# Wavelet token gating, attention and an MLP block over sixteen images

A Trainium2 kernel in raw Bass, and a series of changes to it. Each change is traced through the code, then its result is given.

The kernel walks a software pipeline of slots: each engine runs `body(slot)` for every slot, and `OFF` and `TOFF` give the slot in which an image or an image pair reaches a stage. Slots before 48 and from 96 on are unrolled with static numbers; those between run in a `Fori` loop of sixteen slots a turn. PSUM holds `ps_a` (scores by query), `ps_b` (scores by key), `ps_o` (attention output) and `ps_g`, whose two banks are shared in turn by the stages listed in `GENERAL`. `W_GROUPS`, `W2_SLOT` and `WARM_UP` place the one-time weight scaling, the conversion of the second MLP weight and some unused matmuls into fixed slots. Engines are ordered by semaphores, most of them counted per image, head or pair; `wait_bank` finds the `GENERAL` stage that used a `ps_g` bank before the named stage and waits for the semaphore that says it was emptied.

## The inputs

The reference program's inputs, by name, type and shape:

~~~text
x: float32 [16, 256, 256, 1]
L0_tok_Wa: float32 [1024, 1]
L0_tok_ba: float32 [1]
L0_tok_Wd1: float32 [3072, 3]
L0_tok_bd1: float32 [3]
L0_tok_Wd2: float32 [12288, 3]
L0_tok_bd2: float32 [3]
L0_tok_Wd3: float32 [49152, 3]
L0_tok_bd3: float32 [3]
L0_attn_Wq: float32 [256, 256]
L0_attn_bq: float32 [256]
L0_attn_Wk: float32 [256, 256]
L0_attn_bk: float32 [256]
L0_attn_Wv: float32 [256, 256]
L0_attn_bv: float32 [256]
L0_ffn_w1: float32 [1024, 256]
L0_ffn_b1: float32 [1024]
L0_ffn_w2: float32 [256, 1024]
L0_ffn_b2: float32 [256]
~~~

## The kernel

This version passes the check below. Parts that the changes do not touch are left out, as marked.

~~~python
from contextlib import ExitStack
import concourse.bass as bass
from concourse import mybir
ALU = mybir.AluOpType
ACT = mybir.ActivationFunctionType
AX_X = mybir.AxisListType.X
F32 = mybir.dt.float32
BF16 = mybir.dt.bfloat16
FP16 = mybir.dt.float16
FP8 = mybir.dt.float8e4
I32 = mybir.dt.int32
P = 128
IMAGES = 16
PAIRS = IMAGES // 2
TOK = 256
E = 256
HEADS = 16
HD = E // HEADS
W = 64
HID = 4 * E
EPS = 1e-5
BIG = 3.0e38
PARTS = ((0, 0), (0, 1), (0, 2), (1, 0), (1, 1), (2, 0))
KROWS = HD * len(PARTS)
VW = HD + 1
XC = 8 * 128
D1, D2, D3, DA = 0, 768, 960, 1008
OFF = dict(load_h=-6, ln1_stats=-4, ln1_rstd=-3, ln1_norm=-2, n1_hi=-2, n1_lo=-1, tr1=0, qt=1, q_rest=3, q_mid=4,
           q_low=5, put_q=6, kt=3, k_rest=5, k_mid=6, k_low=7, put_k=8, get0=8, get1=12, sa=12, v=12, v_again=13, max0=16, mt0=18,
           max1=20, mt1=22, load_res=22, sb=20, pv=21, ae0=25, ae1=29, res=30, ln2_stats=31, ln2_rstd=32, ln2_norm=33,
           n2_hi=34, n2_lo=35, tr2=36, up0=37, up1=38, up2=39, up3=40, down=42, out_add=45, store=46)
TOFF = dict(x_load=-28, wave_cols=-23, wave_rows=-22, wave_2=-21, wave_3=-20, dot0=-21, dot1=-21, dot2=-18, dots_2=-18,
            dots_3=-17, sums=-17, logits=-16, expo=-15, gates=-15, scale_deep=-14, scale_1=-13, merge_3=-13, merge_2=-12,
            merge_lo=-11, merge_hi=-10, merge_even=-9, merge_odd=-8, h_store=-7)
FIRST_SLOT = min(TOFF.values())
FIRST_ROUND, LAST_ROUND = 3, 6
LAST_SLOT = 8 * (IMAGES - 1) + max(OFF.values())
W_GROUPS = (dict(max=-8, sum=-7, scale=-7, split=-6, matrices=(0, 3)),
            dict(max=20, sum=22, scale=22, split=24, matrices=(3, 4)))
WARM_UP = {20: 12}
W2_SLOT = 27
GENERAL = ((0, 0, "up3", 0), (0, 1, "tr1", 1), (1, 1, "qt", 0), (2, 0, "down", 1), (3, 0, "kt", 0), (4, 0, "tr2", 1),
           (4, 1, "v", 0), (5, 0, "up0", 1), (6, 0, "up1", 0), (7, 0, "up2", 1))
BANK = {name: bank for _, _, name, bank in GENERAL}
HI_LO = ((0, 0), (0, 1), (1, 0))
N_SCALE = 2.0 ** 11
W_TOP = 2.0 ** 14
W_LEAST = 2.0 ** -100
class Image:
    def __init__(self, r, c):
        self.r, self.c = r, c
        self.par = c % 2
        self.static = isinstance(r, int)
    def count(self, per, add=0):
        k = per * self.c + add
        return k if self.static else self.r * (2 * per) + k
    def half(self, per, add=0):
        k = per * (self.c // 2) + add
        return k if self.static else self.r * per + k
    def past(self, n):
        return not self.static or self.c >= n
    def back(self, n):
        return Image(self.r, self.c - n)
class Slot:
    def __init__(self, r, s):
        self.r, self.s = r, s
        self.static = isinstance(r, int)
    def image(self, off):
        c, rest = divmod(self.s - off, 8)
        if rest or (self.static and not 0 <= c < IMAGES):
            return None
        return Image(self.r, c)
    def stage(self, name):
        return self.image(OFF[name])
    def heads(self, name):
        for j in range(8):
            i = self.image(OFF[name] + j)
            if i is not None:
                yield i, j
    def pair(self, name):
        k, rest = divmod(self.s - TOFF[name], 16)
        if rest or (self.static and not 0 <= k < PAIRS):
            return None
        return Pair(self.r, k)
class Pair:
    def __init__(self, r, k):
        self.r, self.k = r, k
        self.static = isinstance(r, int)
    def count(self, per, add=0):
        k = per * self.k + add
        return k if self.static else self.r * per + k
    def index(self):
        return self.k if self.static else self.r + self.k
    def past(self, n):
        return not self.static or self.k >= n
def run_slots(engine, body):
    for s in range(FIRST_SLOT, 16 * FIRST_ROUND):
        body(Slot(0, s))
    with engine.Fori(FIRST_ROUND, LAST_ROUND) as r:
        for s in range(16):
            body(Slot(r, s))
    for s in range(16 * LAST_ROUND, LAST_SLOT + 1):
        body(Slot(0, s))
def build(nc, x, wqkv, w1, w2, wtok, small, rows, consts, bf16_ones, out):
    h_dram = nc.dram_tensor("h_dram", [IMAGES, TOK, E], F32, kind="Internal").ap()
    qk_dram = nc.dram_tensor("qk_dram", [2, 2, 3, E, TOK], BF16, kind="Internal").ap()
    with ExitStack() as ctx:
        def sb(name, shape, dt=F32):
            return ctx.enter_context(nc.sbuf_tensor(name, shape, dt))
        def ps(name, shape):
            return ctx.enter_context(nc.psum_tensor(name, shape, F32))
        def sem(name):
            return ctx.enter_context(nc.semaphore(name))
# ... lines 114 to 156 left out
        def bands(at, rows_):
            n = rows_ * 16 * rows_
            return [det[:, at + b * n:at + (b + 1) * n].rearrange("p (a b) -> p a b", a=rows_) for b in range(3)]
# ... lines 160 to 165 left out
        n1 = sb("n1", [P, 2, E])
        n1_16 = sb("n1_16", [P, 2, 2, E], FP16)
        n1t = sb("n1t", [P, 2, 2, 2, 6 * W], FP16)
        parts = [sb(f"parts_{t}", [P, 3, 2, TOK], BF16) for t in "qk"]
        rest = [sb(f"rest_{t}", [P, 2, TOK]) for t in "qk"]
        stack = [sb(f"stack_{t}", [KROWS + 1, 2, HEADS, TOK], BF16) for t in "qk"]
        vals = sb("vals", [P, 2, HEADS, 4 * VW])
        maxes = sb("maxes", [P, 2, 2, HEADS])
        neg_max = sb("neg_max", [P, 2, 2, HEADS], BF16)
        ghost_in = sb("ghost_in", [P, 2, 2, HEADS])
        ghost = sb("ghost", [P, 2, 2, HEADS])
        neg_max_row = sb("neg_max_row", [8, 2, TOK], BF16)
        probs = sb("probs", [P, 4, 320])
        den = sb("den", [P, 2, 8])
        rden = sb("rden", [P, 2, 8])
        att = sb("att", [P, 2, E])
        res = sb("res", [P, 2, 2, E])
        h2 = sb("h2", [P, 2, 2, E])
        stats2 = sb("stats2", [P, 2, 6])
        mean_var2 = sb("mean_var2", [P, 2, 2])
        var_eps2 = sb("var_eps2", [P, 2])
        rstd2 = sb("rstd2", [P, 2])
        n2 = sb("n2", [P, 2, E])
        n2_16 = sb("n2_16", [P, 2, 2, E], FP16)
        n2t = sb("n2t", [P, 2, 2, TOK], FP16)
        hid_q = sb("hid_q", [P, HID // P, TOK], FP8)
        mlp_q = sb("mlp_q", [P, 2, E], FP16)
        final = sb("final", [P, 2, E])
        ps_a = ps("ps_a", [P, 2, 512])
        ps_b = ps("ps_b", [P, 2, 512])
        ps_o = ps("ps_o", [P, 2, 512])
        ps_g = ps("ps_g", [P, 2, 512])
        row_ps = [ps_o[:, g, 384:512].bitcast(BF16)[0:8, :] for g in range(2)]
        w_sum_ps = ps_g[:, BANK["up3"], 0:4]
        sums_ps = ps_g[:, BANK["up3"], 0:10]
        w_in = sem("w_in")
        tok_w_in = sem("tok_w_in")
        const_in = sem("const_in")
        x_in = sem("x_in")
        h_stored = sem("h_stored")
        h1_in = [sem(f"h1_in{k}") for k in range(2)]
        res_in = [sem(f"res_in{k}") for k in range(2)]
        qk_put = [sem(f"qk_put{k}") for k in range(2)]
        qk_got = [[sem(f"qk_got{g}{k}") for k in range(2)] for g in range(2)]
        row_in = [[sem(f"row_in{g}{k}") for k in range(2)] for g in range(2)]
        stored = sem("stored")
        S = {n: sem(n) for n in (
            "vals_set", "w_ready", "w_abs_in", "w_sum_done", "w_scale_in", "w_hi", "w_lo",
            "cols_split", "waved", "waved_deep", "dotted", "sums_done", "logits_in", "logits_ok", "expo_done", "scaled", "scaled_deep", "merged",
            "stats1", "rstd1_ready", "n1_ready", "tr1_done", "n1t_ready", "qt_done", "kt_done",
            "q_full", "k_full", "q_high", "k_high", "n1_hi", "n1_lo", "n2_hi", "n2_lo", "scale1", "scale2", "q_rest", "k_rest", "q_mid", "k_mid", "q_low", "k_low",
            "v_done", "vals_in", "vals_ready", "sa_done", "max_done", "neg_max_ready", "mt_done", "row_ready", "ghost_ready",
            "sb_done", "exp_done", "pv_done", "att_half", "h2_ready", "stats2_ready", "rstd2_ready", "n2_ready",
            "tr2_done", "n2t_ready", "up_done", "relu_done", "down_done", "mlp_ready", "final_ready", "pool_step", "eps1", "eps2")}
        emptied = {"tr1": ("n1t_ready", 1, 0), "qt": ("q_full", 1, 0), "kt": ("k_full", 1, 0), "v": ("vals_in", 1, 0),
                   "tr2": ("n2t_ready", 1, 0),
                   "up0": ("relu_done", 4, 0), "up1": ("relu_done", 4, 1), "up2": ("relu_done", 4, 2),
                   "up3": ("relu_done", 4, 3), "down": ("mlp_ready", 1, 0)}
        def wait_bank(pe, slot, stage):
            bank = BANK[stage]
            order = [(s, n) for s, _, n, b in GENERAL if b == bank]
            at = [n for _, n in order].index(stage)
            for back in range(1, 60):
                turn, k = divmod(at - back, len(order))
                s8, name = order[k]
                when = slot.s - slot.s % 8 + 8 * turn + s8
                if slot.static and not 0 <= (when - OFF[name]) // 8 < IMAGES:
                    continue
                sem_name, per, add = emptied[name]
                pe.wait_ge(S[sem_name], Slot(slot.r, when).stage(name).count(per, add + 1))
                return
        def wait_all(engine, *waits):
            ready = [(semaphore, value if isinstance(value, int) else engine.to_reg(value)) for semaphore, value in waits]
            for semaphore, value in ready:
                engine.wait_ge(semaphore, value)
        def wavelet(engine, TT, slot, mine):
            def split_rows(lo, hi, dets, apx):
                TT(apx, lo[:, 0::2, :], lo[:, 1::2, :], ALU.add)
                TT(dets[0], lo[:, 0::2, :], lo[:, 1::2, :], ALU.subtract)
                TT(dets[1], hi[:, 0::2, :], hi[:, 1::2, :], ALU.add)
                return TT(dets[2], hi[:, 0::2, :], hi[:, 1::2, :], ALU.subtract)
            def split_cols(src, lo, hi):
                TT(lo, src[:, :, 0::2], src[:, :, 1::2], ALU.add)
                return TT(hi, src[:, :, 0::2], src[:, :, 1::2], ALU.subtract)
            def merge_rows(a, b, dst):
                TT(dst[:, 0::2, :], a, b, ALU.add)
                TT(dst[:, 1::2, :], a, b, ALU.subtract)
            def merge_cols(lo, hi, dst, op, odd):
                TT(dst[:, :, odd::2], lo, hi, op)
            lo2, hi2 = low[:, 0:4, 0:32], high[:, 0:4, 0:32]
            lo3, hi3 = low[:, 0:2, 0:16], high[:, 0:2, 0:16]
            if (p := slot.pair("wave_cols")) is not None and mine(p):
                engine.wait_ge(x_in, p.count(16, 16))
                if p.past(1):
                    engine.wait_ge(S["merged"], p.count(1))
                split_cols(xb[:], low[:], high[:]).then_inc(S["cols_split"], 1)
            if (p := slot.pair("wave_rows")) is not None and mine(p):
                engine.wait_ge(S["cols_split"], p.count(1, 1))
                split_rows(low[:], high[:], det1, apx1[:])
                engine.drain().then_inc(S["waved"], 1)
            if (p := slot.pair("wave_2")) is not None and mine(p):
                split_cols(apx1[:], lo2, hi2)
                engine.drain()
                split_rows(lo2, hi2, det2, apx2[:])
                engine.drain()
            if (p := slot.pair("wave_3")) is not None and mine(p):
                split_cols(apx2[:], lo3, hi3)
                engine.drain()
                split_rows(lo3, hi3, det3, apx3)
                engine.drain().then_inc(S["waved_deep"], 1)
            if (p := slot.pair("merge_3")) is not None and mine(p):
                engine.wait_ge(S["scaled_deep"], p.count(1, 1))
                merge_rows(apx3, det3[0], lo3)
# ... lines 279 to 282 left out
                engine.drain()
            if (p := slot.pair("merge_2")) is not None and mine(p):
                merge_rows(apx2[:], det2[0], lo2)
                merge_rows(det2[1], det2[2], hi2)
# ... lines 287 to 289 left out
                engine.drain()
            if (p := slot.pair("merge_lo")) is not None and mine(p):
                engine.wait_ge(S["scaled"], p.count(1, 1))
                merge_rows(apx1[:], det1[0], low)
            if (p := slot.pair("merge_hi")) is not None and mine(p):
                merge_rows(det1[1], det1[2], high)
                engine.drain()
            if (p := slot.pair("merge_even")) is not None and mine(p):
                if p.past(1):
                    engine.wait_ge(h_stored, p.count(64))
                merge_cols(low[:], high[:], merged, ALU.add, 0)
            if (p := slot.pair("merge_odd")) is not None and mine(p):
                merge_cols(low[:], high[:], merged, ALU.subtract, 1)
                engine.drain().then_inc(S["merged"], 1)
        with nc.Block() as block:
            @block.sync
            def _(sp):
                def load_tokens(dst, image, semaphore):
                    src = h_dram[image.c if image.static else image.r * 2 + image.c]
                    sp.dma_start(dst, src.rearrange("(b p) e -> p b e", p=P)).then_inc(semaphore, 16)
                def weights():
                    sp.dma_start(wtok_sb[:], wtok).then_inc(tok_w_in, 16)
                    sp.dma_start(consts_sb[:], consts).then_inc(const_in, 16)
                    sp.dma_start(small_sb[:], small).then_inc(w_in, 16)
                    sp.dma_start(rows_sb[:], rows).then_inc(const_in, 16)
                    sp.dma_start(wqkv_sb[:], wqkv).then_inc(w_in, 16)
                    for k in range(2):
                        sp.dma_start(stack[1][KROWS:KROWS + 1, k].rearrange("p h t -> p (h t)").bitcast(F32),
                                     bf16_ones[k:k + 1, :]).then_inc(w_in, 16)
                    sp.dma_start(w1_sb[:], w1).then_inc(w_in, 16)
                    sp.dma_start(w2_raw[:], w2).then_inc(w_in, 16)
                def body(slot):
# ... lines 322 to 361 left out
                    if (i := slot.stage("store")) is not None:
                        sp.wait_ge(S["final_ready"], i.count(1, 1))
                        dst = out[i.c if i.static else i.r * 2 + i.c]
                        sp.dma_start(dst, final[:]).then_inc(stored, 16)
                    if (p := slot.pair("x_load")) is not None:
                        if p.past(1):
                            sp.wait_ge(S["cols_split"], p.count(1))
                        sp.dma_start(xb[:], x[p.index()].rearrange("p (a b) -> p a b", a=8)).then_inc(x_in, 16)
                        if p.static and p.k == 0:
                            weights()
                run_slots(sp, body)
# ... lines 373 to 377 left out
            def _(pool):
# ... lines 379 to 382 left out
                def inverse_std(mv, ve, rs, chain, chain2, i, done):
                    nc.gpsimd.tensor_tensor(ve[:], mv[:, :, 1], eps[:], ALU.add).then_inc(chain, 1)
                    pool.wait_ge(chain, i.count(1, 1))
                    nc.gpsimd.tensor_tensor(ve[:], ve[:], minus_half[:], ALU.pow).then_inc(chain2, 1)
                    pool.wait_ge(chain2, i.count(1, 1))
                    nc.gpsimd.tensor_tensor(rs[:], ve[:], n_scale[:], ALU.mult).then_inc(done, 1)
                def body(slot):
# ... lines 390 to 394 left out
                    if (i := slot.stage("ln2_rstd")) is not None:
# ... lines 396 to 398 left out
                        inverse_std(mean_var2, var_eps2, rstd2, S["eps2"], S["scale2"], i, S["rstd2_ready"])
                    for t, name in enumerate("qk"):
                        if (i := slot.stage(f"{name}_low")) is not None:
                            pool.wait_ge(S[f"{name}_mid"], i.count(1, 1))
# ... lines 403 to 414 left out
                    if (i := slot.stage("out_add")) is not None:
# ... lines 416 to 418 left out
                        nc.gpsimd.tensor_tensor(final[:], mlp_q[:], h2[:, i.par], ALU.add).then_inc(S["final_ready"], 1)
                    wavelet(pool, nc.gpsimd.tensor_tensor, slot, lambda p: not (p.static and p.k == 0))
                run_slots(pool, body)
            @block.scalar
            def _(act):
                def body(slot):
                    def wait_up():
                        for n in range(4):
                            if (i := slot.stage(f"up{n}")) is not None:
                                act.wait_ge(S["up_done"], i.count(4, n + 1))
                                if n == 0 and i.past(1):
                                    act.wait_ge(S["down_done"], i.count(1))
                    if (p := slot.pair("expo")) is not None:
                        act.wait_ge(S["logits_ok"], p.count(1, 1))
                        nc.scalar.activation(expo[:], logit[:], ACT.Exp).then_inc(S["expo_done"], 1)
                    def row_out(g):
                        if (i := slot.stage(f"mt{g}")) is not None:
                            act.wait_ge(S["mt_done"], i.count(2, g + 1))
                            if i.past(1):
                                act.wait_ge(row_in[g][1 - i.par], i.back(1).half(16, 16))
                            nc.scalar.activation(neg_max_row[:, g, :], row_ps[g], ACT.Copy).then_inc(S["row_ready"], 1)
# ... lines 440 to 454 left out
                    def exponential(k):
                        for i, j in slot.heads("sb"):
                            h = 2 * j + k
                            act.wait_ge(S["sb_done"], i.count(HEADS, h + 1))
                            if i.past(1) or h >= 4:
                                act.wait_ge(S["pv_done"], i.count(HEADS, h - 3))
                            nc.scalar.activation(probs[:, h % 4, :], ps_b[:, h % 2, 0:320], ACT.Exp).then_inc(S["exp_done"], 1)
# ... lines 462 to 508 left out
                    for n, group in enumerate(W_GROUPS):
                        if slot.static and slot.s == group["split"]:
                            act.wait_ge(S["w_scale_in"], n + 1)
                            for m in range(*group["matrices"]):
                                whole, split = (wqkv_sb[:, m], wqkv_16[:, 0, m]) if m < 3 else (w1_sb[:], w1_16[:, 0])
# ... lines 514 to 517 left out
            def _(dve):
                V = nc.vector
                def weights_max(n, m0, m1):
                    if n == 0:
                        dve.wait_ge(w_in, 96)
                        V.memset(w_abs[:], 0.0)
                        V.memset(ones[:], 1.0)
                        V.tensor_copy(ident_bf[:], ident)
                        V.tensor_copy(ident_16[:], ident)
                        dve.drain()
                    flat = wqkv_sb[:].rearrange("p m k e -> p m (k e)") if n == 0 else w1_sb[:].rearrange("p k e -> p (k e)")
                    V.tensor_reduce(w_abs[:, m0:m1], flat, AX_X, ALU.max, apply_absolute_value=True)
                    dve.drain().then_inc(S["w_abs_in"], 1)
                def weights_scale(n, m0, m1):
                    dve.wait_ge(S["w_sum_done"], n + 1)
                    V.tensor_scalar(w_sum[:, m0:m1], w_sum_ps[:, m0:m1], W_LEAST, None, ALU.max)
                    dve.drain()
                    V.tensor_scalar(w_sum[:, m0:m1].bitcast(I32), w_sum[:, m0:m1].bitcast(I32), 0x7F800000, None,
# ... lines 536 to 541 left out
                    if n == 0:
                        V.tensor_scalar(w_scale[:, 4:5], w_scale[:, 4:5], float(HD) ** -0.5, None, ALU.mult)
                        V.tensor_scalar(bq, bq, float(HD) ** -0.5, None, ALU.mult)
                    dve.drain().then_inc(S["w_scale_in"], 1)
                def weights_lo(n, m0, m1):
                    dve.wait_ge(S["w_hi"], n + 1)
                    for m in range(m0, m1):
                        whole, hi, lo = ((wqkv_sb[:, m], wqkv_16[:, 0, m], wqkv_16[:, 1, m]) if m < 3 else
                                         (w1_sb[:], w1_16[:, 0], w1_16[:, 1]))
                        V.scalar_tensor_tensor(out=lo, in0=whole, scalar=w_scale[:, m:m + 1], in1=hi,
                                               op0=ALU.mult, op1=ALU.subtract)
                    dve.drain().then_inc(S["w_ready"], 1)
                def second_weights():
                    V.tensor_copy(w2_q[:], w2_raw[:], saturate=False)
                    V.tensor_copy(b2_q[:], b2)
                    dve.drain().then_inc(S["w_ready"], 1)
# ... lines 558 to 565 left out
                def body(slot):
                    wavelet(dve, V.tensor_tensor, slot, lambda p: p.static and p.k == 0)
                    def maximum(k):
                        for i, j in slot.heads("sa"):
                            h = 2 * j + k
                            dve.wait_ge(S["sa_done"], i.count(HEADS, h + 1))
                            V.tensor_reduce(maxes[:, i.par, :, h], ps_a[:, h % 2, 0:384].rearrange("p (b k) -> p b k", b=2),
                                            AX_X, ALU.max).then_inc(S["max_done"], 1)
                    maximum(0)
                    if (i := slot.stage("ln1_stats")) is not None:
# ... lines 576 to 589 left out
                    for o in range(3):
                        if (p := slot.pair(f"dot{o}")) is not None:
                            if o == 0:
                                if p.static and p.k == 0:
                                    dve.wait_ge(tok_w_in, 16)
                                dve.wait_ge(S["waved"], p.count(1, 1))
# ... lines 596 to 612 left out
                    if (p := slot.pair("logits")) is not None:
# ... lines 614 to 616 left out
                        l3 = logit[:, 0:9].rearrange("p (l o) -> p l o", l=3)
                        V.tensor_reduce(logit_max[:], l3, AX_X, ALU.max)
                        V.tensor_scalar(logit[:, 9:10], logit[:, 9:10], -1.0, None, ALU.mult)
                        dve.drain()
# ... lines 621 to 645 left out
                    for g in range(2):
                        if (i := slot.stage(f"max{g}")) is not None:
                            hs = slice(8 * g, 8 * g + 8)
                            dve.wait_ge(S["max_done"], i.count(HEADS, 8 * g + 8))
                            if g == 0 and i.past(2):
                                dve.wait_ge(S["mt_done"], i.count(2, -2))
                            for b in range(2):
                                V.tensor_scalar(neg_max[:, i.par, b, hs], maxes[:, i.par, b, hs], floor[:, b:b + 1], -1.0,
                                                ALU.max, ALU.mult)
                            dve.drain()
                            V.tensor_scalar(ghost_in[:, i.par, :, hs], neg_max[:, i.par, :, hs], 0.0, None,
                                            ALU.min).then_inc(S["neg_max_ready"], 1)
                    for g in range(2):
                        if (i := slot.stage(f"ae{g}")) is not None:
                            dve.wait_ge(S["pv_done"], i.count(HEADS, 8 * g + 8))
                            dve.wait_ge(S["ghost_ready"], i.count(1, 1))
                            if g == 0 and i.past(1):
                                dve.wait_ge(S["h2_ready"], i.count(1))
                            o = ps_o[:, g, 0:8 * 2 * VW].rearrange("p (h b d) -> p b h d", h=8, b=2)
# ... lines 665 to 690 left out
                    if (i := slot.stage("down")) is not None:
# ... lines 692 to 694 left out
                        for b in range(2):
                            last = V.tensor_tensor(mlp_q[:, b], ps_g[:, BANK["down"], b * E:(b + 1) * E], b2_q[:], ALU.add)
                        last.then_inc(S["mlp_ready"], 1)
                    maximum(1)
                    for t, name in enumerate("qk"):
                        if (i := slot.stage(f"{name}_rest")) is not None:
                            dve.wait_ge(S[f"{name}_high"], i.count(1, 1))
                            V.tensor_tensor(rest[t][:], rest[t][:], parts[t][:, 0], ALU.subtract).then_inc(S[f"{name}_rest"], 1)
                    if (i := slot.stage("v")) is not None:
# ... lines 704 to 706 left out
                        for b in range(2):
                            last = V.scalar_tensor_tensor(
                                out=vals[:, i.par, :, b * VW:b * VW + HD],
                                in0=ps_g[:, BANK["v"], b * E:(b + 1) * E].rearrange("p (h d) -> p h d", d=HD),
                                scalar=w_scale[:, 6:7], in1=bv.rearrange("p (h d) -> p h d", d=HD), op0=ALU.mult, op1=ALU.add)
                        last.then_inc(S["vals_in"], 1)
                    if (p := slot.pair("sums")) is not None:
                        dve.wait_ge(S["sums_done"], p.count(1, 1))
                        if p.static and p.k == 0:
                            dve.wait_ge(const_in, 32)
                        V.tensor_tensor(logit[:], sums_ps, logit_scale, ALU.mult).then_inc(S["logits_in"], 1)
                    if slot.static:
                        for n, group in enumerate(W_GROUPS):
                            for when, step in (("max", weights_max), ("scale", weights_scale), ("split", weights_lo)):
                                if slot.s == group[when]:
                                    step(n, *group["matrices"])
                        if slot.s == W2_SLOT:
                            second_weights()
                run_slots(dve, body)
            @block.tensor
            def _(pe):
                mm = nc.tensor.matmul
                def general(stage):
                    return ps_g[:, BANK[stage], :]
                def transposes(src, dst):
                    dst = dst.bitcast(FP16).rearrange("p (s e b t) -> p s e b t", s=2, e=2, b=2)
                    for part in range(2):
                        for e in range(2):
                            for b in range(2):
                                last = nc.tensor.transpose(dst[:, part, e, b, :], src[:, part, b, e * P:(e + 1) * P], ident_16[:])
                    return last
                def product(dst, weights, tokens):
                    for n, (a, b) in enumerate(HI_LO):
                        for k in range(2):
                            last = mm(dst, weights(a, k), tokens(b, k), start=(n + k == 0), stop=(n == len(HI_LO) - 1 and k == 1))
                    return last
                def scores_by_query(i, h):
                    q, k, dst = stack[0][0:KROWS, i.par, h, :], stack[1][0:KROWS, i.par, h, :], ps_a[:, h % 2, :]
                    mm(dst[:, 0:128], q[:, 0:128], k[:, 0:128], start=True, stop=True)
                    mm(dst[W:P, 128:192], q[:, 64:128], k[:, 128:192], start=True, stop=True)
                    mm(dst[:, 192:320], q[:, 128:256], k[:, 128:256], start=True, stop=True)
                    mm(dst[W:P, 320:384], q[:, 192:256], k[:, 64:128], start=True, stop=True).then_inc(S["sa_done"], 1)
                def scores_by_key(i, h):
                    q, k, dst = stack[0][:, i.par, h, :], stack[1][:, i.par, h, :], ps_b[:, h % 2, :]
                    mm(dst[:, 0:128], k[:, 0:128], q[:, 0:128], start=True, stop=True)
                    mm(dst[:, 128:256], k[:, 128:256], q[:, 128:256], start=True, stop=True)
                    mm(dst[0:W, 256:320], k[:, 128:192], q[:, 64:128], start=True, stop=True)
                    mm(dst[W:P, 256:320], k[:, 64:128], q[:, 192:256], start=True, stop=True).then_inc(S["sb_done"], 1)
                def attend(i, h):
                    pr, v = probs[:, h % 4, :], vals[:, i.par, h, :]
                    dst = ps_o[:, h // 8, (h % 8) * 2 * VW:(h % 8 + 1) * 2 * VW]
                    mm(dst[:, 0:VW], pr[:, 0:128], v[:, 0:VW], start=(h % 8 == 0), stop=False, skip_group_check=True)
                    mm(dst[:, VW:2 * VW], pr[:, 128:256], v[:, VW:2 * VW], start=False, stop=False, skip_group_check=True)
                    mm(dst[W:P, :], pr[:, 256:320], v[:, 2 * VW:4 * VW], start=False, stop=True,
                       skip_group_check=True).then_inc(S["pv_done"], 1)
                def body(slot):
                    if slot.static and slot.s in WARM_UP:
                        for n in range(WARM_UP[slot.s]):
                            mm(ps_b[:, 1, :], ident_16[:], wqkv_16[:, 0, n % 3].rearrange("p k e -> p (k e)"), start=True, stop=True)
                    for n, group in enumerate(W_GROUPS):
                        if slot.static and slot.s == group["sum"]:
                            pe.wait_ge(S["w_abs_in"], n + 1)
                            if n == 1:
                                wait_bank(pe, slot, "up1")
                            mm(w_sum_ps, ones[:], w_abs[:], start=True, stop=True).then_inc(S["w_sum_done"], 1)
                    def heads(j8):
                        for i, j in slot.heads("sb"):
                            h = 2 * j + j8
                            if h % 8 == 0:
                                pe.wait_ge(row_in[h // 8][i.par], i.half(16, 16))
                            if i.past(1) or h >= 2:
                                pe.wait_ge(S["exp_done"], i.count(HEADS, h - 1))
                            if not i.past(2) and h == 0:
                                pe.wait_ge(w_in, 96)
                            scores_by_key(i, h)
                        for i, j in slot.heads("sa"):
                            h = 2 * j + j8
                            if h % 8 == 0:
                                pe.wait_ge(qk_got[h // 8][i.par], i.half(96, 96))
                            if i.past(1) or h >= 2:
                                pe.wait_ge(S["max_done"], i.count(HEADS, h - 1))
                            else:
                                pe.wait_ge(S["vals_set"], 1)
                            scores_by_query(i, h)
                        for i, j in slot.heads("pv"):
                            h = 2 * j + j8
                            if h == 0:
                                pe.wait_ge(S["vals_ready"], i.count(1, 1))
                            if h % 8 == 0:
                                pe.wait_ge(S["row_ready"], i.count(2, h // 8 + 1))
                            pe.wait_ge(S["exp_done"], i.count(HEADS, h + 1))
                            attend(i, h)
                    def wait_down():
                        if (i := slot.stage("down")) is not None:
                            pe.wait_ge(S["relu_done"], i.count(4, 4))
                            wait_bank(pe, slot, "down")
                    wait_down()
                    heads(0)
                    for g in range(2):
                        if (i := slot.stage(f"mt{g}")) is not None:
                            pe.wait_ge(S["neg_max_ready"], i.count(2, g + 1))
                            if i.past(1):
                                pe.wait_ge(S["att_half"], i.count(2, g - 1))
                            for b in range(2):
                                last = nc.tensor.transpose(row_ps[g][:, b * P:(b + 1) * P],
                                                           neg_max[:, i.par, b, 8 * g:8 * g + 8], ident_bf[:])
                            last.then_inc(S["mt_done"], 1)
                    for n, group in enumerate(W_GROUPS):
                        if slot.static and slot.s == group["scale"] + 1:
                            pe.wait_ge(S["w_scale_in"], n + 1)
                    if (p := Slot(slot.r, slot.s - 1).pair("sums")) is not None:
                        pe.wait_ge(S["logits_in"], p.count(1, 1))
                    stages = [(place, name) for s8, place, name, _ in GENERAL if (slot.s - s8) % 8 == 0]
                    if stages[0][0] == 1:
                        heads(1)
                    for n, (place, name) in enumerate(stages):
                        if n == 1:
                            heads(1)
                        i = slot.stage(name)
                        if i is None:
                            continue
                        g = general(name)
                        if name == "tr1":
                            pe.wait_ge(S["n1_lo"], i.count(1, 1))
                            wait_bank(pe, slot, name)
                            if not i.past(1):
                                pe.wait_ge(S["w_ready"], 1)
                            transposes(n1_16, g).then_inc(S["tr1_done"], 1)
                        elif name in ("qt", "kt"):
                            t = "qk".index(name[0])
                            pe.wait_ge(S["n1t_ready"], i.count(1, 1))
                            wait_bank(pe, slot, name)
                            for e in range(2):
                                dst = g[:, e * TOK:(e + 1) * TOK]
                                if t == 0:
                                    def tokens(part, k):
                                        return n1t[:, i.par, part, k, 0:TOK]
                                else:
                                    dst = dst.rearrange("p (b t) -> p b t", b=2)
                                    def tokens(part, k):
                                        return n1t[:, i.par, part, k, :].rearrange("p (a t) -> p a t", a=2)[:, :, 0:P]
                                last = product(dst, lambda part, k: wqkv_16[:, part, t, k, e * P:(e + 1) * P], tokens)
                            last.then_inc(S[f"{name}_done"], 1)
# ... lines 850 to 855 left out
                        elif name == "tr2":
# ... lines 857 to 860 left out
                            transposes(n2_16, g).then_inc(S["tr2_done"], 1)
                        elif name in ("up0", "up1", "up2", "up3"):
                            n = int(name[2])
                            pe.wait_ge(S["n2t_ready"], i.count(1, 1))
# ... lines 865 to 870 left out
                        else:
# ... lines 872 to 875 left out
                            last.then_inc(S["down_done"], 1)
                    if len(stages) == 1 and stages[0][0] == 0:
                        heads(1)
                    if (p := slot.pair("sums")) is not None:
                        if p.static and p.k == 0:
                            pe.wait_ge(const_in, 32)
                        pe.wait_ge(S["dotted"], p.count(1, 1))
                        wait_bank(pe, Slot(slot.r, slot.s + 1), "up3")
                        mm(sums_ps, same_image, dots[:], start=True, stop=True).then_inc(S["sums_done"], 1)
                run_slots(pe, body)
def kernel(x, L0_tok_Wa, L0_tok_ba, L0_tok_Wd1, L0_tok_bd1, L0_tok_Wd2, L0_tok_bd2, L0_tok_Wd3, L0_tok_bd3,
# ... lines 887 to 891 left out
    def a(v):
        return np.asarray(v)
    strips = np.concatenate([np.arange(0, 16), np.arange(24, 32), np.arange(16, 24)])
    pixels = a(x).reshape(PAIRS, 2, 32, 8, 2, P)[:, :, strips].transpose(0, 1, 4, 2, 3, 5).reshape(PAIRS, P, XC)
    def band_weights(wd, rows_):
        w = a(wd).reshape(3, 32, rows_, 2, 16 * rows_, 3)[:, strips].transpose(5, 3, 1, 0, 2, 4)
        return w.reshape(3, 64, 3 * 16 * rows_ * rows_)
# ... lines 899 to 903 left out
    def k_major(w):
        return a(w).T.reshape(-1, P, w.shape[0]).transpose(1, 0, 2)
    def by_partition(v):
        return a(v).reshape(-1, P).T
    def on_all(v):
        return np.broadcast_to(a(v)[None], (P, v.shape[0]))
    def feature_major(w):
        return a(w).reshape(2, 8, HD, -1).transpose(0, 2, 1, 3).reshape(a(w).shape)
# ... lines 912 to 923 left out
    bf16_ones = np.full((2, HEADS * TOK // 2), 0x3F803F80, np.uint32).view(np.float32)
    host = dict(x=pixels, wqkv=wqkv, w1=k_major(L0_ffn_w1), w2=k_major(L0_ffn_w2), wtok=wtok, small=small, rows=rows,
                consts=consts, bf16_ones=bf16_ones)
    host = {k: np.ascontiguousarray(v) for k, v in host.items()}
    nc = bacc.Bacc("TRN2", target_bir_lowering=False, num_devices=1)
    aps = {k: nc.dram_tensor(k, v.shape, mybir.dt.from_np(v.dtype), kind="ExternalInput").ap() for k, v in host.items()}
    out = nc.dram_tensor("out", [IMAGES, P, 2, E], F32, kind="ExternalOutput").ap()
# ... lines 931 to 935 left out
~~~

## The check

Each version is built for the chip and then run in the instruction-level simulator with its race detector on. The run must end, and the outputs must be finite and agree with the reference within bounds. A version can fail by a data race (a PSUM bank conflict among them), a semaphore race, a deadlock, NaN or inf, wrong values, a read of memory that it has not written, or a refusal by the build. The simulator fills memory that was never written with NaN and refuses most reads of bytes that still belong to an earlier tile.

## Change 1, to the kernel above

~~~diff
--- before.py
+++ after.py
@@ -36,9 +36,9 @@
 FIRST_ROUND, LAST_ROUND = 3, 6
 LAST_SLOT = 8 * (IMAGES - 1) + max(OFF.values())
 W_GROUPS = (dict(max=-8, sum=-7, scale=-7, split=-6, matrices=(0, 3)),
-            dict(max=20, sum=22, scale=22, split=24, matrices=(3, 4)))
-WARM_UP = {20: 12}
-W2_SLOT = 27
+            dict(max=22, sum=24, scale=24, split=26, matrices=(3, 4)))
+WARM_UP = {21: 12}
+W2_SLOT = 30
 GENERAL = ((0, 0, "up3", 0), (0, 1, "tr1", 1), (1, 1, "qt", 0), (2, 0, "down", 1), (3, 0, "kt", 0), (4, 0, "tr2", 1),
            (4, 1, "v", 0), (5, 0, "up0", 1), (6, 0, "up1", 0), (7, 0, "up2", 1))
 BANK = {name: bank for _, _, name, bank in GENERAL}
@@ -767,7 +767,7 @@
                         if slot.static and slot.s == group["sum"]:
                             pe.wait_ge(S["w_abs_in"], n + 1)
                             if n == 1:
-                                wait_bank(pe, slot, "up1")
+                                wait_bank(pe, slot, "up3")
                             mm(w_sum_ps, ones[:], w_abs[:], start=True, stop=True).then_inc(S["w_sum_done"], 1)
                     def heads(j8):
                         for i, j in slot.heads("sb"):
~~~

The second group of `W_GROUPS` moves two slots later, `W2_SLOT` becomes 30, the twelve warm-up matmuls move from slot 20 to 21, and the second weight-sum matmul calls `wait_bank` with `"up3"`. Two things are to be checked: whether the `"up3"` wait covers the last reader of the bank under `w_sum_ps`, and whether `ps_b[:, 1, :]` holds no scores still unread by `exponential` when the warm-up writes it.

For slot 24, `wait_bank` starts from `"up3"` in bank 0's order `up3`, `qt`, `kt`, `v`, `up1`. One step back is `up1` at slot 22, image (22 − 38) // 8 = −2, which is skipped. Two steps back is `v` at slot 20, image 1, so the wait is `vals_in` at 2, raised by the vector engine's read of that result. No other writer uses the bank between slots 20 and 24, so this place holds.

`OFF["sb"]` is 20. In slot 20 the tensor engine puts image 0's head 0 into `ps_b[:, 0, :]` and then, in `heads(1)`, head 1 into `ps_b[:, 1, :]`, raising `sb_done` to 2. `exponential` waits for that 2 and reads `ps_b[:, h % 2, 0:320]` with `h` equal to 1.

The warm-up now opens the slot 21 body. `if i.past(1) or h >= 2` skips the `exp_done` wait for heads 0 and 1; head 3, which waits for 2, comes later in slot 21. The twelve writes into `ps_b[:, 1, :]` are therefore unordered against the scalar read of that bank, and `start=True` replaces unread scores.

Verdict: it fails with a data race.

Result: the version failed with a data race.

~~~text
PsumBankConflict: PSUM bank conflict (core 0): Activation READ(ps_b) and the earlier PE WRITE(ps_b) both use PSUM bank 3, partitions 0-31, and nothing orders them: the earlier instruction is PE instruction #209 and engine Activation is only synchronized with PE instructions through #190. Two engines may not access one 2048-byte PSUM bank within the same 32-partition quadrant at the same time, reads included and whether or not their bytes overlap (here partitions 0-127 on PE and 0-127 on Activation): the bank is one single-ported RAM per partition and the hardware does not arbitrate. On trn2 the NEFF runs to completion and NRT reports TRAINIUM_NC_ERROR_TYPE_PSUM_COLLISION (NRT_EXEC_COMPLETED_WITH_ERR, code 1004), a colliding read can return corrupted data and a colliding Activation or DVE write is mostly dropped; measured for every pairing of a PE write, an Activation read or write and a DVE read or write in one block, clean across quadrants and across banks. Order the two with a semaphore wait, or put them on different banks. (neuron-cc's scheduler fences such pairs, in a pass concourse does not run; Tile serializes the accesses to each PSUM bank.)
[cut]
~~~

## Change 2, to the kernel above

~~~diff
--- before.py
+++ after.py
@@ -767,7 +767,7 @@
                         if slot.static and slot.s == group["sum"]:
                             pe.wait_ge(S["w_abs_in"], n + 1)
                             if n == 1:
-                                wait_bank(pe, slot, "up1")
+                                wait_bank(pe, slot, "up3")
                             mm(w_sum_ps, ones[:], w_abs[:], start=True, stop=True).then_inc(S["w_sum_done"], 1)
                     def heads(j8):
                         for i, j in slot.heads("sb"):
@@ -811,9 +811,6 @@
                                 last = nc.tensor.transpose(row_ps[g][:, b * P:(b + 1) * P],
                                                            neg_max[:, i.par, b, 8 * g:8 * g + 8], ident_bf[:])
                             last.then_inc(S["mt_done"], 1)
-                    for n, group in enumerate(W_GROUPS):
-                        if slot.static and slot.s == group["scale"] + 1:
-                            pe.wait_ge(S["w_scale_in"], n + 1)
                     if (p := Slot(slot.r, slot.s - 1).pair("sums")) is not None:
                         pe.wait_ge(S["logits_in"], p.count(1, 1))
                     stages = [(place, name) for s8, place, name, _ in GENERAL if (slot.s - s8) % 8 == 0]
~~~

The second weight-sum matmul calls `wait_bank` with `"up3"` instead of `"up1"`, and the tensor engine's waits on `w_scale_in` are removed. Two things are to be checked: whether `weights_scale` has read `w_sum_ps` before the next tensor write to that bank in each group, and whether the bank's previous contents, from `v`, have been read before the second sum overwrites them.

In group 0 `weights_scale` reads `w_sum_ps` in slot −7 and ends in `dve.drain()`. The next tensor write to bank 0 is the `sums` product of pair 1 in slot −1, which waits for `dotted` at 2. That count stands for pair 1's dot products, which the vector body starts in slot −21 + 16 = −5, behind the drain.

In group 1 the read closes the vector body of slot 22, and the next write is `qt` in slot 25. In slot 24, `heads(0)` runs `sa` for image 1, head 8, and waits for `max_done` at 16 + 7 = 23. Head 6 supplies it, through `maximum(0)` in slot 23, behind the slot 22 drain. Both groups are ordered.

For the second sum, `"up3"` in slot 22 skips `up1` at slot 14 (image −3) and finds `v` at slot 12, so it asks only for `vals_in` at 1. The matmul also waits for `w_abs_in` at 2, though. `weights_max` raises it by a drain at the tail of slot 20, after the `v` branch of that body has read image 1's result. The old contents are read first.

Verdict: it passes the check.

Result: the version passed the check.

## Change 3, to the kernel above

~~~diff
--- before.py
+++ after.py
@@ -36,9 +36,9 @@
 FIRST_ROUND, LAST_ROUND = 3, 6
 LAST_SLOT = 8 * (IMAGES - 1) + max(OFF.values())
 W_GROUPS = (dict(max=-8, sum=-7, scale=-7, split=-6, matrices=(0, 3)),
-            dict(max=20, sum=22, scale=22, split=24, matrices=(3, 4)))
+            dict(max=22, sum=24, scale=24, split=26, matrices=(3, 4)))
 WARM_UP = {20: 12}
-W2_SLOT = 27
+W2_SLOT = 30
 GENERAL = ((0, 0, "up3", 0), (0, 1, "tr1", 1), (1, 1, "qt", 0), (2, 0, "down", 1), (3, 0, "kt", 0), (4, 0, "tr2", 1),
            (4, 1, "v", 0), (5, 0, "up0", 1), (6, 0, "up1", 0), (7, 0, "up2", 1))
 BANK = {name: bank for _, _, name, bank in GENERAL}
@@ -196,7 +196,7 @@
         ps_o = ps("ps_o", [P, 2, 512])
         ps_g = ps("ps_g", [P, 2, 512])
         row_ps = [ps_o[:, g, 384:512].bitcast(BF16)[0:8, :] for g in range(2)]
-        w_sum_ps = ps_g[:, BANK["up3"], 0:4]
+        w_sum_ps = ps_g[:, BANK["up1"], 0:4]
         sums_ps = ps_g[:, BANK["up3"], 0:10]
         w_in = sem("w_in")
         tok_w_in = sem("tok_w_in")
@@ -767,7 +767,7 @@
                         if slot.static and slot.s == group["sum"]:
                             pe.wait_ge(S["w_abs_in"], n + 1)
                             if n == 1:
-                                wait_bank(pe, slot, "up1")
+                                wait_bank(pe, slot, "up3")
                             mm(w_sum_ps, ones[:], w_abs[:], start=True, stop=True).then_inc(S["w_sum_done"], 1)
                     def heads(j8):
                         for i, j in slot.heads("sb"):
~~~

The second group of `W_GROUPS` moves two slots later, `W2_SLOT` becomes 30, `w_sum_ps` is indexed by `BANK["up1"]`, and the second weight-sum matmul calls `wait_bank` with `"up3"`. Two things are to be checked: whether that wait covers the last reader of the bank `w_sum_ps` now names, and whether `w_ready` still orders the later weight splits and `second_weights` before the matmuls that use them.

`GENERAL` gives `up1` and `up3` the same bank, 0, so `ps_g[:, BANK["up1"], 0:4]` is the same storage. In slot 24 the `"up3"` search skips `up1` at slot 22 (image −2) and stops at `v` of slot 20, image 1: `vals_in` at 2, raised by the last vector read of that result. `up1` and `up3` first run in slots 38 and 40, and `qt`, `kt` and `sums` have no turn in slots 21 to 24, so nothing else writes bank 0 in between. Behind the sum, slot 25 waits for `w_scale_in` at 2, since `scale` + 1 is 25, and that wait stands in the body before the `qt` products. The bank is covered on both sides.

`w_ready` is raised by drains in vector slots −6, 26 and 30, in the same sequence of group 0, group 1, `second_weights`, so each count keeps its meaning. The first users are `up0` in slot 37 and `down` in slot 42. Before `up0`, `heads(0)` of slot 37 runs image 3, head 2, and waits for `max_done` at 48 + 1 = 49, which `maximum(0)` of slot 36 raises. The vector queue reaches that after the drains of slots 26 and 30, so the weights are complete.

Verdict: it passes the check.

Result: the version passed the check.

## Change 4, to the kernel above

~~~diff
--- before.py
+++ after.py
@@ -767,7 +767,7 @@
                         if slot.static and slot.s == group["sum"]:
                             pe.wait_ge(S["w_abs_in"], n + 1)
                             if n == 1:
-                                wait_bank(pe, slot, "up1")
+                                wait_bank(pe, slot, "up3")
                             mm(w_sum_ps, ones[:], w_abs[:], start=True, stop=True).then_inc(S["w_sum_done"], 1)
                     def heads(j8):
                         for i, j in slot.heads("sb"):
~~~

The second weight-sum matmul, in slot 22, calls `wait_bank` with `"up3"` instead of `"up1"`. Two things are to be checked: whether the image and semaphore count that `wait_bank` selects, together with the wait on `w_abs_in`, order the matmul after the read of the `v` result of slot 20, and whether the next writer of that bank follows the read of `w_sum_ps` by `weights_scale`.

In slot 22 the search from `"up3"` goes back to `up1` at slot 14, image (14 − 38) // 8 = −3, which is skipped, and then to `v` at slot 12, image 0. The wait is thus `vals_in` at 1, while the `v` result of slot 20 belongs to image 1 and raises it to 2. The line above the `if`, however, waits for `w_abs_in` at `n + 1` = 2. The second increment comes from `weights_max` at the tail of the vector body in slot 20, below the branch `if (i := slot.stage("v")) is not None:`, and rides on `dve.drain()`. The Trainium skill's page "PSUM — Partial Sum Buffer" says a drain waits for the engine to go fully idle, so both reads of image 1 are over when the sum is written.

After slot 22, `up1` and `up3` have no image until slots 38 and 40, so the next writer of bank 0 is `qt` in slot 25. In slot 23, `scale` + 1, the tensor engine waits for `w_scale_in` at 2. `weights_scale` raises it by its last drain, behind the `tensor_scalar` that reads `w_sum_ps`.

Verdict: it passes the check.

Result: the version passed the check.

## Change 5, on top of change 2

~~~diff
--- before.py
+++ after.py
@@ -36,9 +36,9 @@
 FIRST_ROUND, LAST_ROUND = 3, 6
 LAST_SLOT = 8 * (IMAGES - 1) + max(OFF.values())
 W_GROUPS = (dict(max=-8, sum=-7, scale=-7, split=-6, matrices=(0, 3)),
-            dict(max=20, sum=22, scale=22, split=24, matrices=(3, 4)))
+            dict(max=22, sum=24, scale=24, split=26, matrices=(3, 4)))
 WARM_UP = {20: 12}
-W2_SLOT = 27
+W2_SLOT = 30
 GENERAL = ((0, 0, "up3", 0), (0, 1, "tr1", 1), (1, 1, "qt", 0), (2, 0, "down", 1), (3, 0, "kt", 0), (4, 0, "tr2", 1),
            (4, 1, "v", 0), (5, 0, "up0", 1), (6, 0, "up1", 0), (7, 0, "up2", 1))
 BANK = {name: bank for _, _, name, bank in GENERAL}
~~~

The second group of `W_GROUPS` moves two slots later, to 22, 24, 24 and 26, and `W2_SLOT` becomes 30. Two things are to be checked: whether the `"up3"` wait in slot 24 covers the last reader of the bank that `w_sum_ps` occupies, and whether `weights_scale` has read `w_sum_ps` before the `qt` products of slot 25 write that bank.

In slot 24 the search from `"up3"` skips `up1` at slot 22 (image −2) and finds `v` at slot 20, image 1, so the sum waits for `vals_in` at 2. The vector engine raises that on its last read of the `v` result, and no writer of bank 0 stands between. The first place holds.

`weights_scale` now runs at the tail of the vector body in slot 24, after `maximum(0)` and `maximum(1)` for image 1's heads 8 and 9, which bring `max_done` to 25 and 26. In slot 25 the tensor engine's `heads(0)` runs head 10 and waits for 25; `heads(1)` runs head 11 and waits for 26. Both counts exist before `weights_scale` starts.

Then comes `qt` for image 3. Its `n1t_ready` wait at 4 concerns the `tr1` result in bank 1. Its `wait_bank` skips `up3` and `up1` and again asks for `vals_in` at 2, met since slot 20. The version it starts from has no tensor wait on `w_scale_in`. The first `qt` matmul thus writes columns 0 to 255 of bank 0, over `w_sum_ps`, unordered against the vector read of those sums.

Verdict: it fails with a data race.

Result: the version failed with a data race.

~~~text
PsumBankConflict: PSUM bank conflict (core 0): PE WRITE(ps_g) and the earlier DVE READ(ps_g) both use PSUM bank 6, partitions 0-31, and nothing orders them: the earlier instruction is DVE instruction #251 and engine PE is only synchronized with DVE instructions through #250. Two engines may not access one 2048-byte PSUM bank within the same 32-partition quadrant at the same time, reads included and whether or not their bytes overlap (here partitions 0-127 on DVE and 0-127 on PE): the bank is one single-ported RAM per partition and the hardware does not arbitrate. On trn2 the NEFF runs to completion and NRT reports TRAINIUM_NC_ERROR_TYPE_PSUM_COLLISION (NRT_EXEC_COMPLETED_WITH_ERR, code 1004), a colliding read can return corrupted data and a colliding Activation or DVE write is mostly dropped; measured for every pairing of a PE write, an Activation read or write and a DVE read or write in one block, clean across quadrants and across banks. Order the two with a semaphore wait, or put them on different banks. (neuron-cc's scheduler fences such pairs, in a pass concourse does not run; Tile serializes the accesses to each PSUM bank.)
[cut]
~~~
